# A change to a kernel

A Trainium2 kernel in Tile for eight cores. Each change is traced through the code before it is run; then its result is given, and at the end why.

## The inputs

From the reference program:

~~~python
kernel_name = 'mk_adaln_d1_jaxref_r8_604416'
~~~

The reference program's inputs, by name, type and shape, before any split over the cores:

~~~text
L0_attn_x: bfloat16 [32, 256, 128]
L0_attn_w_qkv: bfloat16 [384, 128]
L0_attn_b_qkv: bfloat16 [384]
L0_attn_w1_write: bfloat16 [64, 128]
L0_attn_w2_write: bfloat16 [64, 128]
L0_attn_w1_read: bfloat16 [64, 128]
L0_attn_w2_read: bfloat16 [64, 128]
L0_attn_w_out: bfloat16 [128, 128]
L0_attn_b_out: bfloat16 [128]
L0_attn_decay_logits: bfloat16 [16]
L0_attn_bias_scale: bfloat16 [16]
L0_ffn_Wg: bfloat16 [128, 8]
L0_ffn_W1: bfloat16 [8, 128, 256]
L0_ffn_W2: bfloat16 [8, 128, 256]
L0_ffn_W3: bfloat16 [8, 256, 128]
L0_c: bfloat16 [32, 128]
L0_wmod: bfloat16 [128, 768]
~~~

## The kernel

This version passes the check below.

~~~python
from concourse import mybir
import concourse.bass as bass
A = mybir.AluOpType
AF = mybir.ActivationFunctionType
AX = mybir.AxisListType
F = mybir.dt.float32
BF = mybir.dt.bfloat16
HF = mybir.dt.float16
SH = ("core_a", "core_b", "hbm")
def input_shard_spec():
    return {"L0_attn_x": (SH, None, None), "L0_c": (SH, None)}
def bcast(ap, axis, n):
    ap = ap.unsqueeze(axis)
    shape = list(ap.shape)
    shape[axis] = n
    return ap.to_broadcast(shape)
def kernel(tc, ins, outs):
    nc = tc.nc
    V, S, G, T = nc.vector, nc.scalar, nc.gpsimd, nc.tensor
    NB = 4
    x_d = ins["L0_attn_x"]
    out_v = outs[0].rearrange("(r b) (p n) d -> b p r (n d)", r=8, n=2)
    from contextlib import ExitStack
    with ExitStack() as es:
        cp = es.enter_context(tc.sbuf_pool(name="const", bufs=1))
        wk = es.enter_context(tc.sbuf_pool(name="work", bufs=2))
        big = es.enter_context(tc.sbuf_pool(name="big", bufs=3))
        dr = es.enter_context(tc.tile_pool(name="dram", bufs=1, space=bass.MemoryType.DRAM))
        ET = mybir.EngineType
        ms = es.enter_context(ExitStack())
        ms.enter_context(tc.manual_schedule(engines={ET.PE, ET.Activation, ET.DVE, ET.Pool, ET.SP}))
        x = cp.tile([128, NB, 2, 128], BF, name="x")
        def load_x(eng, b0, b1):
            eng.dma_start(out=x[:, b0:b1].rearrange("p b n d -> p b (n d)"), in_=x_d[b0:b1].rearrange("b (p n) d -> p b (n d)", n=2))
        c_sb = cp.tile([4, 128], BF, name="c_sb")
        wmod = cp.tile([128, 768], BF, name="wmod")
        wraw = cp.tile([128, 5, 128], BF, name="wraw")
        load_x(nc.sync, 0, 1)
        S.dma_start(out=c_sb[:], in_=ins["L0_c"][:, :])
        S.dma_start(out=wmod[:], in_=ins["L0_wmod"][:, :])
        S.preload_act_table_set("natural_log_exp_and_others")
        G.dma_start(out=wraw[:, 0:3, :], in_=ins["L0_attn_w_qkv"].rearrange("(s p) d -> p s d", p=128))
        for i, nm in enumerate(["w1_read", "w2_read", "w1_write", "w2_write"]):
            nc.sync.dma_start(out=wraw[64 * (i % 2):64 * (i % 2) + 64, 3 + i // 2, :], in_=ins["L0_attn_" + nm][:, :])
        bq = cp.tile([128, 384], BF, name="bq")
        V.memset(bq[:], 0.0)
        nc.sync.dma_start(out=bq[0:1, :], in_=ins["L0_attn_b_qkv"][:].unsqueeze(0))
        dl = cp.tile([128, 2, 16], BF, name="dl")
        nc.sync.dma_start(out=dl[:, 0, :], in_=ins["L0_attn_decay_logits"][:].partition_broadcast(128))
        nc.sync.dma_start(out=dl[:, 1, :], in_=ins["L0_attn_bias_scale"][:].partition_broadcast(128))
        load_x(nc.sync, 1, 4)
        woT = cp.tile([128, 128], BF, name="woT")
        nc.sync.dma_start_transpose(woT[:].unsqueeze(1), ins["L0_attn_w_out"][:, :])
        bout = cp.tile([1, 128], BF, name="bout")
        wg = cp.tile([128, 8], BF, name="wg")
        w1 = cp.tile([128, 8, 256], BF, name="w1")
        w2 = cp.tile([128, 8, 256], BF, name="w2")
        w3 = cp.tile([128, 8, 2, 128], BF, name="w3")
        gbo = cp.tile([128, NB, 128], HF, name="gbo")
        tieb = cp.tile([128, 8], F, name="tieb")
        mhalf = cp.tile([128, 2], F, name="mhalf")
        euler = cp.tile([128, 2], F, name="euler")
        nc.sync.dma_start(out=bout[:], in_=ins["L0_attn_b_out"][:].unsqueeze(0))
        nc.sync.dma_start(out=wg[:], in_=ins["L0_ffn_Wg"][:, :])
        nc.sync.dma_start(out=w3[:].rearrange("p e k d -> p (e k) d"), in_=ins["L0_ffn_W3"].rearrange("e (k p) d -> p (e k) d", p=128))
        ident = cp.tile([128, 128], BF, name="ident")
        G.memset(ident[:].bitcast(F), 0.0)
        G.affine_select(ident[:], ident[:], pattern=[[1, 128]], compare_op=A.not_equal, fill=1.0, base=0, channel_multiplier=-1)
        epst = cp.tile([128, 1], F, name="epst")
        V.memset(epst[:], 1e-5)
        onesb = cp.tile([128, 1], BF, name="onesb")
        V.memset(onesb[:], 1.0)
        row0 = cp.tile([128, 128], HF, name="row0")
        V.memset(row0[:], 0.0)
        V.memset(row0[0:1, :], 1.0)
        hT = [cp.tile([128, 257], HF, name=f"hT{b}") for b in range(NB)]
        for b in range(NB):
            V.memset(hT[b][:, 0:1], 0.0)
        identh = cp.tile([128, 128], HF, name="identh")
        K2 = [cp.tile([128, 8, 128], BF, name=f"K2_{i}") for i in range(2)]
        x1 = [cp.tile([128, 2, 128], F, name=f"x1_{b}") for b in range(NB)]
        h2T = [cp.tile([128, 256], HF, name=f"h2T{b}") for b in range(NB)]
        hw = [cp.tile([128, 8, 256], BF, name=f"hw{b}") for b in range(NB)]
        ys = [cp.tile([128, 256], BF, name=f"ys{b}") for b in range(NB)]
        ev = [cp.tile([128, 8, 256], BF, name=f"ev{b}") for b in range(NB)]
        WB = [cp.tile([128, 8, 256], BF, name=f"wb{i}") for i in range(2)]
        gab = cp.tile([128, NB, 2, 128], F, name="gab")
        wo = cp.tile([128, NB, 128], HF, name="wo")
        mod = cp.tile([128, 6, 4], F, name="mod")
        wqkvT = cp.tile([128, 384], BF, name="wqkvT")
        wl = cp.tile([128, 2, 2, 6, 16], BF, name="wl")
        fac = cp.tile([128, 2, 2, 16], F, name="fac")
        wmf = cp.tile([128, 2, 128], F, name="wmf")
        scT = cp.tile([128, 4], F, name="scT")
        scb = cp.tile([128, 4], BF, name="scb")
        rcs = cp.tile([128, NB + 1, 32], F, name="rcs")
        oki = cp.tile([1, 1], mybir.dt.int32, name="oki")
        with tc.psum_pool(name="psU", bufs=1) as pu, tc.psum_pool(name="psA", bufs=1) as ps:
            def mt(shape, dt, name, tag="p"):
                return ps.tile(shape, dt, name=name, tag=tag, bufs={"p": 2, "z": 1}[tag])
            def stats(src, mv, n):
                st = wk.tile([128, n, 6], F, name="st", bufs=3)
                for i in range(n):
                    V.bn_stats(st[:, i, :], src[:, i, :])
                for i in range(n):
                    V.bn_aggr(mv[:, i, :], st[:, i, :])
            xn = [cp.tile([128, 2, 128], HF, name=f"xn{b}") for b in range(NB)]
            mv1 = cp.tile([128, NB, 2, 2], F, name="mv1")
            rs1 = cp.tile([128, NB, 2], F, name="rs1")
            nm1 = cp.tile([128, NB, 2], F, name="nm1")
            def norm1(b0, b1, E):
                for b in range(b0, b1):
                    stats(x[:, b], mv1[:, b], 2)
                rs, nm = rs1[:, b0:b1].rearrange("p b n -> p (b n)"), nm1[:, b0:b1].rearrange("p b n -> p (b n)")
                mv = mv1[:, b0:b1].rearrange("p b n s -> p (b n) s")
                if b0:
                    yield
                S.activation(rs, mv[:, :, 1], AF.Ln, bias=epst[:])
                S.activation(rs, rs, AF.Exp, scale=-0.5)
                yield
                V.scalar_tensor_tensor(nm, mv[:, :, 0], -1.0, rs, op0=A.mult, op1=A.mult)
                for b in range(b0, b1):
                    for n in range(2):
                        E.tensor_scalar(xn[b][:, n, :], x[:, b, n, :], rs1[:, b, n:n + 1], nm1[:, b, n:n + 1], op0=A.mult, op1=A.add)
                yield
            ctp = mt([128, 4], BF, "ctp")
            T.transpose(ctp[:], c_sb[:], ident[0:4, 0:4])
            ce = cp.tile([128, 4], F, name="ce")
            S.activation(ce[:], ctp[:], AF.Exp, scale=-1.0)
            n0 = norm1(0, 1, V)
            next(n0)
            V.tensor_scalar_add(ce[:], ce[:], 1.0)
            V.reciprocal(ce[:], ce[:])
            V.tensor_tensor(scb[:], ctp[:], ce[:], op=A.mult)
            V.tensor_tensor(scT[:], ctp[:], ce[:], op=A.mult)
            next(n0)
            mp = mt([128, 6, 4], F, "mp", "z")
            for j in (0, 1, 3, 4):
                T.matmul(mp[:, j, :], lhsT=wmod[:, j * 128:(j + 1) * 128], rhs=scb[:], start=True, stop=True)
            tl = mt([128, 2, 128], BF, "tl")
            for i in range(2):
                T.transpose(tl[:, i, :], wraw[:, 3 + i, :], ident[:])
            mpv = mp[:].rearrange("p (a j) b -> p a j b", a=2)
            mov = mod[:].rearrange("p (a j) b -> p a j b", a=2)
            V.tensor_copy(mov[:, :, 0, :], mpv[:, :, 0, :])
            V.tensor_scalar_add(mov[:, :, 1, :], mpv[:, :, 1, :], 1.0)
            for rw in range(2):
                src = tl[:, rw, :].rearrange("p (w h c) -> p w c h", w=2, c=4)
                for w in range(2):
                    (S.copy if rw else V.tensor_copy)(wl[:, rw, w, 0:4, :], src[:, w])
                    (S.copy if rw else V.tensor_copy)(wl[:, rw, w, 4:6, :], src[:, w, 1:3, :])
            def w_qkv():
                tp = mt([128, 3, 128], BF, "tp", "z")
                for i in range(3):
                    T.transpose(tp[:, i, :], wraw[:, i, :], ident[:])
                S.mul(wqkvT[:, 0:128], tp[:, 0, :], 8 ** -0.5)
                S.copy(wqkvT[:, 128:384], tp[:, 1:3, :].rearrange("p a b -> p (a b)"))
            qtok = [cp.tile([128, 2, 2112], BF, name=f"qtok{i}") for i in range(2)]
            ktok = [cp.tile([128, 2, 8, 128], BF, name=f"ktok{i}") for i in range(2)]
            vtok = [cp.tile([128, 2, 16, 9], HF, name=f"vtok{b}") for b in range(NB)]
            msk = cp.tile([128, 2, 64], BF, name="msk")
            pos = cp.tile([128, 2], F, name="pos")
            G.iota(pos[:], pattern=[[128, 2]], base=-128, channel_multiplier=1, allow_small_or_imprecise_dtypes=True)
            def zero_tok(i):
                for kb in range(2):
                    G.memset(qtok[i][:, kb, 0:2048].rearrange("p (h x) -> p h x", x=128)[:, :, 0:64].bitcast(F), 0.0)
                    G.memset(ktok[i][:, kb, :, 0:64].bitcast(F), 0.0)
            def mask_tok(i, E, kbs=(0, 1)):
                cpy = S.copy if E is S else E.tensor_copy
                for kb in kbs:
                    cpy(qtok[i][:, kb, 0:2048].rearrange("p (h x) -> p h x", x=128)[:, :, 64:128], bcast(msk[:, 0], 1, 16))
                    cpy(ktok[i][:, kb, :, 64:128], bcast(msk[:, 1], 1, 8))
            G.memset(msk[:], 0.0)
            G.memset(msk[:, 1, 0:31], 1.0)
            G.affine_select(msk[:, 0, 0:31], msk[:, 0, 0:31], pattern=[[-4, 31]], compare_op=A.is_ge, fill=-1e36, base=-4, channel_multiplier=1)
            G.affine_select(msk[:, 1, 0:31], msk[:, 1, 0:31], pattern=[[-4, 31]], compare_op=A.is_ge, fill=0.0, base=-4, channel_multiplier=1)
            for j in range(4):
                G.affine_select(msk[:, 0, 31:63], msk[:, 0, 31:63], pattern=[[-4, 32]], compare_op=A.not_equal, fill=2.0 ** (-34 * (j - 2)), base=-j, channel_multiplier=1)
                G.affine_select(msk[:, 1, 31:63], msk[:, 1, 31:63], pattern=[[-4, 32]], compare_op=A.not_equal, fill=-2.0 ** (17 + 34 * (j - 2)), base=-j, channel_multiplier=1)
            zero_tok(0)
            for b in range(NB):
                G.memset(vtok[b][:, :, :, 8:9], 1.0)
            for i in range(2):
                G.memset(K2[i][64:128].rearrange("p i x -> p (i x)").bitcast(F), 0.0)
            lnd = cp.tile([128, 16], F, name="lnd")
            lnc = cp.tile([128, 16], F, name="lnc")
            arg = cp.tile([128, 2, 2, 16], F, name="arg")
            def decay():
                V.tensor_scalar_max(lnd[:], dl[:, 0, :], -40.0)
                S.activation(lnd[:], lnd[:], AF.Exp, scale=-1.0)
                S.activation(lnd[:], lnd[:], AF.Ln, bias=1.0)
                yield
                V.tensor_scalar_min(lnc[:], lnd[:], 0.51)
                yield
                for kb in range(2):
                    G.tensor_scalar(arg[:, kb, 0, :], lnc[:], pos[:, kb:kb + 1], -1.0, op0=A.mult, op1=A.mult)
                    G.tensor_scalar(arg[:, kb, 1, :], lnc[:], pos[:, kb:kb + 1], 1.0, op0=A.mult, op1=A.mult)
                S.activation(fac[:], arg[:], AF.Exp)
                yield
                V.tensor_tensor(fac[:, :, 0, :], fac[:, :, 0, :], bcast(dl[:, 1, :], 1, 2), op=A.mult)
                yield
            def guard_decay():
                G.tensor_scalar(rcs[:, NB, 0:16], lnd[:], 1e20 / 0.51, 1e-20, op0=A.mult, op1=A.add)
                G.tensor_copy(rcs[:, NB, 16:32], rcs[:, NB, 0:16])
            def late_setup():
                V.tensor_copy(identh[:], ident[:])
                G.memset(mhalf[:], -0.5)
                G.memset(euler[:], 2.718281828459045)
                G.iota(tieb[:], pattern=[[1, 8]], base=0, channel_multiplier=0, allow_small_or_imprecise_dtypes=True)
                G.tensor_scalar(tieb[:], tieb[:], -1e-6, 0.0, op0=A.mult, op1=A.add)
                G.memset(gbo[:].bitcast(F), 0.0)
                S.copy(wmf[:], wmod[:].rearrange("p (a j d) -> p a j d", a=2, j=3)[:, :, 2])
                yield
                gp = mt([4, 2, 128], F, "gp", "z")
                for i in range(2):
                    T.matmul(gp[:, i, :], lhsT=scT[:], rhs=wmf[:, i], start=True, stop=True)
                yield
                gm = cp.tile([4, 2, 128], F, name="gm")
                gs = cp.tile([4, 2, 128], F, name="gs")
                gv = cp.tile([4, 2, 128], F, name="gv")
                V.tensor_scalar(gs[:], gp[:], 0.0, 2.0, op0=A.is_ge, op1=A.mult)
                S.copy(gv[:], gp[:])
                V.scalar_tensor_tensor(gm[:], gv[:], -1.0, gv[:], op0=A.mult, op1=A.max)
                V.tensor_scalar_max(gm[:], gm[:], 0.25)
                V.scalar_tensor_tensor(gm[:], gs[:], -1.0, gm[:], op0=A.add, op1=A.mult)
                yield
                gd = dr.tile([4, 256], F, name="gd")
                G.dma_start(out=gd[:], in_=gm[:].rearrange("b a d -> b (a d)"))
                for _ in range(2):
                    yield
                G.dma_start(out=gab[:].rearrange("p b a d -> p (b a d)"), in_=gd[:].rearrange("b x -> (b x)").partition_broadcast(128))
                for _ in range(3):
                    yield
                G.tensor_tensor(gbo[0:1], gab[0:1, :, 0, :], bcast(bout[:], 1, NB), op=A.mult)
                V.tensor_tensor(wo[:], gab[:, :, 0, :], bcast(woT[:], 1, NB), op=A.mult)
                yield
            res = {}
            def q_(v, o):
                return v[..., o:o + 8]
            def proj(b, kb, P, qkv, tag):
                cur = hT[b][:, 1 + 128 * kb:129 + 128 * kb]
                prv = hT[b][:, 128 * kb:128 + 128 * kb]
                pb = mt([128, 2, 6, 2, 16], F, "pb", tag)
                pbv = pb[:].rearrange("p w c r h -> p (w c) r h")
                T.matmul(pbv[:, :, 0, :], lhsT=cur, rhs=wl[:, 0].rearrange("p w c h -> p (w c h)"), start=True, stop=True)
                T.matmul(pbv[:, 6:12, 1, :], lhsT=cur, rhs=wl[:, 1, 1].rearrange("p c h -> p (c h)"), start=True, stop=True)
                T.matmul(pbv[:, 0:6, 1, :], lhsT=prv, rhs=wl[:, 1, 0].rearrange("p c h -> p (c h)"), start=True, stop=True)
                S.copy(P[:].rearrange("p w c k r h -> p (w c) k (r h)")[:, :, kb, :], pbv.rearrange("p w r h -> p w (r h)"))
                pa = mt([128, 384], F, "pa", tag)
                T.matmul(pa[:], lhsT=cur, rhs=wqkvT[:], start=True, stop=False)
                T.matmul(pa[:], lhsT=row0[:], rhs=bq[:], start=False, stop=True)
                if kb == 0:
                    V.tensor_copy(qkv[:, kb, :], pa[:])
                else:
                    S.copy(qkv[:, kb, :], pa[:])
            def phase_p(b):
                E = V
                xp = mt([128, 256], F, "xp")
                xpv = xp[:].rearrange("p (q n) -> p n q", n=2)
                for n in range(2):
                    T.matmul(xpv[:, n, :], lhsT=xn[b][:, n, :], rhs=ident[:], start=True, stop=True)
                if b == 0:
                    w_qkv()
                yield
                V.tensor_scalar(hT[b][:, 1:257], xp[:], mod[:, 1, b:b + 1], mod[:, 0, b:b + 1], op0=A.mult, op1=A.add)
                if b == 0:
                    V.tensor_scalar_mul(bq[0:1, 0:128], bq[0:1, 0:128], 8 ** -0.5)
                yield
                q, k, v = qtok[b % 2], ktok[b % 2], vtok[b]
                P = wk.tile([128, 2, 6, 2, 2, 16], BF, name="P")
                qkv = wk.tile([128, 2, 384], F, name="qkv")
                qv = q[:].rearrange("p k (w y) -> p k w y", w=2)[:, :, :, 0:1024].rearrange("p k w (i x) -> p k w i x", x=128)
                kv = k[:, :, :, 0:64].rearrange("p k i (w x) -> p k w i x", w=2)
                q5 = qkv[:, :, 0:128].rearrange("p k (w i e) -> p k w i e", w=2, e=8)
                k5 = qkv[:, :, 128:256].rearrange("p k (w i e) -> p k w i e", w=2, e=8)
                def split(kb, what="hl"):
                    cpy = S.copy if b == 0 and kb == 1 else G.tensor_copy
                    if "h" in what:
                        for w in range(2):
                            cpy(qv[:, kb, w, :, 0:16].rearrange("p i (r e) -> p i r e", r=2), bcast(q5[:, kb, w], 2, 2))
                            cpy(kv[:, kb, w].rearrange("p i (r e) -> p i r e", r=4)[:, :, 0:3:2, :], bcast(k5[:, kb, w], 2, 2))
                    if "l" not in what:
                        return
                    G.tensor_tensor(q_(qv[:, kb], 16), q5[:, kb], q_(qv[:, kb], 0), op=A.subtract)
                    G.tensor_tensor(q_(kv[:, kb], 8), k5[:, kb], q_(kv[:, kb], 0), op=A.subtract)
                for kb in range(2):
                    proj(b, kb, P, qkv, "p")
                    yield
                p1 = P[:, 0].rearrange("p c k r h -> p c (k r h)")
                p2 = P[:, 1].rearrange("p c k r h -> p c (k r h)")
                L = wk.tile([128, 6, 64], BF, name="L")
                Y = wk.tile([128, 6, 64], BF, name="Y")
                split(0)
                V.tensor_tensor(Y[:, 0:3], p1[:, 1:4], bcast(p2[:, 0], 1, 3), op=A.mult)
                V.tensor_tensor(Y[:, 3:6], p1[:, 3:6], p2[:, 2:5], op=A.mult)
                V.tensor_tensor(L[:, 0:3], bcast(p1[:, 0], 1, 3), p2[:, 1:4], op=A.mult)
                V.tensor_tensor(L[:, 3:6], p1[:, 2:5], p2[:, 3:6], op=A.mult)
                yield
                V.tensor_tensor(L[:], L[:], Y[:], op=A.subtract)
                V.tensor_tensor(Y[:], L[:], L[:], op=A.mult)
                split(1, "hl" if b else "h")
                yield
                if b == 0:
                    split(1, "l")
                ss = wk.tile([128, 64], F, name="ss")
                V.tensor_reduce(ss[:], Y[:].rearrange("p c m -> p m c"), axis=AX.X, op=A.add)
                V.tensor_scalar_max(ss[:], ss[:], 1e-24)
                yield
                S.activation(ss[:], ss[:], AF.Ln)
                S.activation(ss[:], ss[:], AF.Exp, scale=-0.5)
                qk = wk.tile([128, 2, 16, 8], F, name="qk")
                qf = qkv[:, :, 0:128].rearrange("p k (h e) -> p k h e", e=8)
                kf = qkv[:, :, 128:256].rearrange("p k (h e) -> p k h e", e=8)
                V.tensor_tensor(qk[:], qf, kf, op=A.mult)
                yield
                g = wk.tile([128, 2, 2, 16], F, name="g")
                V.tensor_tensor(g[:].rearrange("p k r h -> p (k r h)"), ss[:], fac[:].rearrange("p k r h -> p (k r h)"), op=A.mult)
                Lv = L[:].rearrange("p c (k r w i) -> p k r w i c", k=2, r=2, w=2)
                gv_ = g[:].rearrange("p k r (w i) -> p k r w i", w=2)
                Q = wk.tile([128, 2, 16, 128], BF, name="Q", bufs=3)
                K = wk.tile([128, 2, 8, 128], BF, name="K", bufs=3)
                vd = wk.tile([128, 32, 9], BF, name="vd")
                res[b] = (Q, K, vd)
                for kb in range(2):
                    V.tensor_tensor(kv[:, kb, :, :, 24:27], Lv[:, kb, 1, :, :, 3:6], bcast(gv_[:, kb, 1], 3, 3), op=A.mult)
                    V.tensor_tensor(kv[:, kb, :, :, 27:30], Lv[:, kb, 1, :, :, 0:3], bcast(gv_[:, kb, 1], 3, 3), op=A.mult)
                    V.tensor_tensor(qv[:, kb, :, :, 24:30], Lv[:, kb, 0], bcast(gv_[:, kb, 0], 3, 6), op=A.mult)
                nc.sync.dma_start_transpose(K[:, 0], k[:, 0].rearrange("p i x -> p (i x)"))
                nc.sync.dma_start_transpose(Q[:, 0, 0:8], q[:, 0, 0:1024])
                nc.sync.dma_start_transpose(Q[:, 0, 8:16], q[:, 0, 1024:2048])
                nc.sync.dma_start_transpose(Q[:, 1], q[:, 1, 0:2048])
                nc.sync.dma_start_transpose(K[:, 1], k[:, 1].rearrange("p i x -> p (i x)"))
                yield
                pd = wk.tile([128, 32], F, name="pd")
                V.tensor_reduce(pd[:], qk[:].rearrange("p k h e -> p (k h) e"), axis=AX.X, op=A.add)
                V.tensor_scalar(pd[:], pd[:], -80.0, 80.0, op0=A.max, op1=A.min)
                V.tensor_copy(v[:, :, :, 0:8], qkv[:, :, 256:384].rearrange("p k (h e) -> p k h e", e=8))
                yield
                S.activation(pd[:], pd[:], AF.Exp)
                yield
                G.tensor_tensor(vd[:], v[:].rearrange("p k h e -> p (k h) e"), bcast(pd[:], 2, 9), op=A.mult)
                yield
                V.tensor_copy(K2[b % 2][0:64], K[0:64, 0])
                yield
            TY = ((0, 0), (0, 1), (1, 1))
            su, pt = {}, {}
            def a_su(s):
                b, ty, h0 = s // 6, s % 6 // 2, 8 * (s % 2)
                Q, K, vd = res[b]
                kb, qb = TY[ty]
                ks = K2[b % 2] if ty == 1 else K[:, kb]
                u = su[s] = pu.tile([128, 8, 128], F, name="su", offset=4096 * (s % 2))
                for m in range(8):
                    T.matmul(u[:, m, :], lhsT=ks[:, m, :], rhs=Q[:, qb, h0 + m, :], start=m % 4 == 0, stop=m % 4 == 3, skip_group_check=True)
            def a_exp(s):
                p = pt[s] = big.tile([128, 8, 128], BF, name="pt", bufs=4)
                S.activation(p[:].rearrange("p m q -> p (m q)"), su.pop(s)[:].rearrange("p m q -> p (m q)"), AF.Exp)
            def a_pv(s):
                b, ty, h0 = s // 6, s % 6 // 2, 8 * (s % 2)
                kb, qb = TY[ty]
                if s % 6 == 0:
                    vd = res[b][2]
                    op = res[b, "op"] = ps.tile([128, 2, 16, 9], F, name="op", tag="op", bufs=1)
                    T.matmul(op[:].rearrange("p k h e -> p (k h e)"), lhsT=ident[:], rhs=vd[:].rearrange("p m e -> p (m e)"), start=True, stop=False, skip_group_check=True)
                op, p = res[b, "op"], pt.pop(s)
                for m in range(8):
                    T.matmul(op[:, qb, h0 + m, :], lhsT=p[:, m, :], rhs=vtok[b][:, kb, h0 + m, :], start=False, stop=s % 6 == 5 and m == 7, skip_group_check=True)
            def phase_z(b):
                op = res[b, "op"]
                om = op[:].rearrange("p k h e -> p (k h) e")
                rc = rcs[:, b]
                V.reciprocal(rc, om[:, :, 8])
                o = wk.tile([128, 2, 128], HF, name="o")
                V.tensor_tensor(o[:].rearrange("p k (h e) -> p (k h) e", e=8), om[:, :, 0:8], bcast(rc, 2, 8), op=A.mult)
                yield
                to = mt([128, 2, 128], HF, "to", "z")
                for kb in range(2):
                    T.transpose(to[:, kb, :], o[:, kb, :], identh[:])
                oT = wk.tile([128, 256], HF, name="oT")
                V.tensor_copy(oT[:], to[:].rearrange("p k t -> p (k t)"))
                yield
                wp = mt([128, 2, 128], F, "wp", "z")
                for n in range(2):
                    T.matmul(wp[:, n, :], lhsT=row0[:], rhs=gbo[:, b, :], start=True, stop=False)
                    T.matmul(wp[:, n, :], lhsT=oT[:].rearrange("p (q n) -> p n q", n=2)[:, n, :], rhs=wo[:, b, :], start=False, stop=True)
                V.tensor_tensor(x1[b][:], wp[:], x[:, b], op=A.add)
                mv = wk.tile([128, 2, 2], F, name="mv")
                rs = wk.tile([128, 2], F, name="rs")
                nm = wk.tile([128, 2], F, name="nm")
                stats(x1[b], mv, 2)
                yield
                if b < NB - 1:
                    S.activation(rs[:], mv[:, :, 1], AF.Ln, bias=epst[:])
                    S.activation(rs[:], rs[:], AF.Exp, scale=-0.5)
                else:
                    G.tensor_scalar(rs[:], mv[:, :, 1], 1.0, 1e-5, op0=A.mult, op1=A.add)
                    G.tensor_tensor(rs[:], rs[:], mhalf[:], op=A.pow)
                V.scalar_tensor_tensor(nm[:], mv[:, :, 0], -1.0, rs[:], op0=A.mult, op1=A.mult)
                xn2 = wk.tile([128, 2, 128], HF, name="xn2")
                for n in range(2):
                    V.tensor_scalar(xn2[:, n, :], x1[b][:, n, :], rs[:, n:n + 1], nm[:, n:n + 1], op0=A.mult, op1=A.add)
                yield
                th = mt([128, 2, 128], HF, "th", "z")
                for n in range(2):
                    T.transpose(th[:, n, :], xn2[:, n, :], identh[:])
                V.tensor_scalar(h2T[b][:], th[:].rearrange("p n t -> p (n t)"), mod[:, 4, b:b + 1], mod[:, 3, b:b + 1], op0=A.mult, op1=A.add)
                yield
                lp = mt([128, 2, 8], F, "lp", "z")
                for n in range(2):
                    T.matmul(lp[:, n, :], lhsT=h2T[b][:, 128 * n:128 * n + 128], rhs=wg[:], start=True, stop=True)
                lg = wk.tile([128, 2, 8], F, name="lg")
                V.tensor_tensor(lg[:], lp[:], bcast(tieb[:], 1, 2), op=A.add)
                mx = wk.tile([128, 2, 8], F, name="mx")
                for n in range(2):
                    V.max(mx[:, n, :], lg[:, n, :])
                ed = wk.tile([128, 2], F, name="ed")
                V.tensor_tensor(ed[:], mx[:, :, 1], mx[:, :, 0], op=A.subtract)
                yield
                if b < NB - 1:
                    S.activation(ed[:], ed[:], AF.Exp)
                else:
                    G.tensor_tensor(ed[:], euler[:], ed[:], op=A.pow)
                k1 = wk.tile([128, 2, 8], F, name="k1")
                k2 = wk.tile([128, 2, 8], F, name="k2")
                V.tensor_tensor(k2[:], lg[:], mx[:, :, 1:2].to_broadcast([128, 2, 8]), op=A.is_ge)
                V.tensor_tensor(k1[:], lg[:], mx[:, :, 0:1].to_broadcast([128, 2, 8]), op=A.is_ge)
                wt = wk.tile([128, 3, 2], F, name="wt")
                V.tensor_scalar_add(wt[:, 0], ed[:], 1.0)
                V.reciprocal(wt[:, 0], wt[:, 0])
                V.tensor_tensor(wt[:, 1], ed[:], wt[:, 0], op=A.mult)
                V.tensor_tensor(wt[:, 2], wt[:, 0], wt[:, 1], op=A.subtract)
                cw = wk.tile([128, 2, 8], BF, name="cw")
                V.tensor_tensor(k2[:], k2[:], bcast(wt[:, 1], 2, 8), op=A.mult)
                V.tensor_tensor(k1[:], k1[:], bcast(wt[:, 2], 2, 8), op=A.mult)
                V.tensor_tensor(cw[:], k1[:], k2[:], op=A.add)
                yield
                tcw = mt([8, 2, 128], BF, "tcw", "z")
                for n in range(2):
                    T.transpose(tcw[:, n, :], cw[:, n, :], ident[:])
                cwT = wk.tile([8, 256], BF, name="cwT")
                V.tensor_copy(cwT[:], tcw[:].rearrange("p n t -> p (n t)"))
                cd = dr.tile([8, 256], BF, name=f"cd{b}")
                nc.sync.dma_start(out=cd[:], in_=cwT[:])
                for _ in range(3):
                    yield
                wb = WB[b % 2]
                nc.sync.dma_start(out=wb[:].rearrange("p e t -> p (e t)"), in_=cd[:].rearrange("e t -> (e t)").partition_broadcast(128))
                res[b, "wb"] = wb
                if b < NB - 1:
                    for _ in range(4):
                        yield
                    scale_h(b)
                    yield
            def scale_h(b):
                G.tensor_tensor(hw[b][:], res[b, "wb"][:], bcast(h2T[b][:], 1, 8), op=A.mult)
            M, U = {}, {}
            H = [[cp.tile([128, 2, 256], BF, name=f"{nm}{i}") for nm in ("silu", "hh")] for i in range(3)]
            def m_uv(j):
                if j < 2:
                    U[j] = pu.tile([128, 2, 256], F, name="u", offset=4096 * j), pu.tile([128, 2, 256], F, name="v", offset=4096 * j + 2048)
                uv(j, *U[j % 2])
            def uv(j, u, v):
                b, e = j // 8, j % 8
                for m in range(2):
                    T.matmul(u[:, m, :], lhsT=w1[:, e, 128 * m:128 * m + 128], rhs=h2T[b][:], start=True, stop=True)
                for m in range(2):
                    T.matmul(v[:, m, :], lhsT=w2[:, e, 128 * m:128 * m + 128], rhs=hw[b][:, e, :], start=True, stop=True)
            def m_act(j):
                act(*U[j % 2], *H[j % 3])
            def act(u, v, sl, hh):
                S.activation(sl[:], u[:], AF.Silu)
                V.tensor_tensor(hh[:], sl[:], v[:], op=A.mult)
            def m_y(j):
                b, e = j // 8, j % 8
                if j == 0:
                    M["y", b] = mt([128, 2, 128], F, "yp")
                mm_y(j, M["y", b % 2], H[j % 3][1])
            def mm_y(j, yp, hh):
                e = j % 8
                for m in range(2):
                    for n in range(2):
                        T.matmul(yp[:, n, :], lhsT=hh[:, m, 128 * n:128 * n + 128], rhs=w3[:, e, m, :], start=(e == 0 and n == 0 and m == 0), stop=(e == 7 and m == 1), skip_group_check=True)
            def m_out(b):
                yt = wk.tile([128, 2, 128], F, name="yt")
                V.tensor_tensor(yt[:], M["y", b % 2][:], bcast(gab[:, b, 1, :], 1, 2), op=A.mult)
                (V if b == NB - 1 else G).tensor_tensor(ys[b][:].rearrange("p (n d) -> p n d", n=2), yt[:], x1[b][:], op=A.add)
            def m_slot(j, last):
                if j + 1 <= last:
                    m_uv(j + 1)
                if j >= 1:
                    m_y(j - 1)
                if j <= last:
                    m_act(j)
                if j % 8 == 0 and j:
                    m_out(j // 8 - 1)
            def fallback():
                with tc.sbuf_pool(name="fb", bufs=1) as fp:
                    dm = fp.tile([128, 256], F, name="dm")
                    past = fp.tile([128, 256], F, name="past")
                    neg = fp.tile([128, 256], F, name="neg")
                    G.iota(dm[:], pattern=[[-1, 256]], base=128, channel_multiplier=1, allow_small_or_imprecise_dtypes=True)
                    V.tensor_scalar(past[:], dm[:], 0.0, None, op0=A.is_gt)
                    V.tensor_scalar(neg[:], dm[:], 0.0, -1e30, op0=A.is_lt, op1=A.mult)
                    V.tensor_scalar_max(dm[:], dm[:], 0.0)
                    lf = fp.tile([128, 16], F, name="lf")
                    la = fp.tile([128, 16], F, name="la")
                    V.tensor_scalar_mul(lf[:], dl[:, 0, :], -1.0)
                    V.tensor_tensor(la[:], lf[:], dl[:, 0, :], op=A.max)
                    S.activation(la[:], la[:], AF.Exp, scale=-1.0)
                    S.activation(la[:], la[:], AF.Ln, bias=1.0)
                    V.scalar_tensor_tensor(lf[:], lf[:], 0.0, la[:], op0=A.max, op1=A.add)
                    zr = fp.tile([128, 288], BF, name="zr")
                    G.memset(zr[:], 0.0)
                    for i in range(2):
                        G.memset(qtok[i][:], 0.0)
                    G.memset(ktok[0][:], 0.0)
                    k = ktok[0]
                    qs, ql = [t_[:].rearrange("p k (w y) -> p k w y", w=2)[:, :, :, 0:1024].rearrange("p k w (i x) -> p k w i x", x=128) for t_ in qtok]
                    kv = k[:, :, :, 0:64].rearrange("p k i (w x) -> p k w i x", w=2)
                    for b in range(NB):
                        fb_attn(b, fp, dm, past, neg, lf, zr, qs, ql, kv)
                        for _ in phase_z(b):
                            pass
                    scale_h(NB - 1)
                    for j in range(8):
                        uv(j, *U[1])
                        act(*U[1], *H[j % 3])
                        if j < 7:
                            mm_y(j, M["y", 0], H[j % 3][1])
                    uv(8, *U[0])
            def fb_attn(b, fp, dm, past, neg, lf, zr, qs, ql, kv):
                P = wk.tile([128, 2, 6, 2, 2, 16], BF, name="P")
                qkv = wk.tile([128, 2, 384], F, name="qkv")
                q5 = qkv[:, :, 0:128].rearrange("p k (w i e) -> p k w i e", w=2, e=8)
                k5 = qkv[:, :, 128:256].rearrange("p k (w i e) -> p k w i e", w=2, e=8)
                for kb in range(2):
                    proj(b, kb, P, qkv, "z")
                    for r in range(2):
                        V.tensor_copy(q_(qs[:, kb], 8 * r), q5[:, kb])
                        V.tensor_copy(q_(kv[:, kb], 16 * r), k5[:, kb])
                    V.tensor_tensor(q_(qs[:, kb], 16), q5[:, kb], q_(qs[:, kb], 0), op=A.subtract)
                    V.tensor_tensor(q_(kv[:, kb], 8), k5[:, kb], q_(kv[:, kb], 0), op=A.subtract)
                p1 = P[:, 0].rearrange("p c k r h -> p c (k r h)")
                p2 = P[:, 1].rearrange("p c k r h -> p c (k r h)")
                L = wk.tile([128, 6, 64], BF, name="L")
                Y = wk.tile([128, 6, 64], BF, name="Y")
                V.tensor_tensor(Y[:, 0:3], p1[:, 1:4], bcast(p2[:, 0], 1, 3), op=A.mult)
                V.tensor_tensor(Y[:, 3:6], p1[:, 3:6], p2[:, 2:5], op=A.mult)
                V.tensor_tensor(L[:, 0:3], bcast(p1[:, 0], 1, 3), p2[:, 1:4], op=A.mult)
                V.tensor_tensor(L[:, 3:6], p1[:, 2:5], p2[:, 3:6], op=A.mult)
                V.tensor_tensor(L[:], L[:], Y[:], op=A.subtract)
                V.tensor_tensor(Y[:], L[:], L[:], op=A.mult)
                ss = wk.tile([128, 64], F, name="ss")
                V.tensor_reduce(ss[:], Y[:].rearrange("p c m -> p m c"), axis=AX.X, op=A.add)
                V.tensor_scalar_max(ss[:], ss[:], 1e-24)
                S.activation(ss[:], ss[:], AF.Ln)
                S.activation(ss[:], ss[:], AF.Exp, scale=-0.5)
                g4 = ss[:].rearrange("p (k r h) -> p k r h", k=2, r=2)
                V.tensor_tensor(g4[:, :, 0, :], g4[:, :, 0, :], bcast(dl[:, 1, :], 1, 2), op=A.mult)
                Lv = L[:].rearrange("p c (k r w i) -> p k r w i c", k=2, r=2, w=2)
                gv_ = g4.rearrange("p k r (w i) -> p k r w i", w=2)
                for kb in range(2):
                    V.tensor_tensor(kv[:, kb, :, :, 24:27], Lv[:, kb, 1, :, :, 3:6], bcast(gv_[:, kb, 1], 3, 3), op=A.mult)
                    V.tensor_tensor(kv[:, kb, :, :, 27:30], Lv[:, kb, 1, :, :, 0:3], bcast(gv_[:, kb, 1], 3, 3), op=A.mult)
                    V.tensor_tensor(ql[:, kb, :, :, 24:30], Lv[:, kb, 0], bcast(gv_[:, kb, 0], 3, 6), op=A.mult)
                QS = wk.tile([128, 2, 16, 128], BF, name="Q", bufs=3)
                QL = wk.tile([128, 2, 16, 128], BF, name="Q", bufs=3)
                K = wk.tile([128, 2, 8, 128], BF, name="K", bufs=3)
                for kb in range(2):
                    for dst, t_, w in ((K, ktok[0][:, kb].rearrange("p i x -> p (i x)"), 0), (QS, qtok[0][:, kb], 0), (QS, qtok[0][:, kb], 1), (QL, qtok[1][:, kb], 0), (QL, qtok[1][:, kb], 1)):
                        tz = mt([128, 8, 128], BF, "tz", "z")
                        for i in range(8):
                            T.transpose(tz[:, i, :], t_[:, 1024 * w + 128 * i:1024 * w + 128 * i + 128], ident[:])
                        V.tensor_copy(dst[:, kb, 8 * w:8 * w + 8, :], tz[:])
                op = res[b, "op"] = ps.tile([128, 2, 16, 9], F, name="op", tag="op", bufs=1)
                T.matmul(op[:].rearrange("p k h e -> p (k h e)"), lhsT=ident[:], rhs=zr[:], start=True, stop=False, skip_group_check=True)
                for qb in range(2):
                    j0 = 128 - 128 * qb
                    for h0 in range(0, 16, 2):
                        sd, si = U[1]
                        for m in range(2):
                            for kb in range(qb + 1):
                                j = j0 + 128 * kb
                                T.matmul(sd[:, m, j:j + 128], lhsT=QS[:, qb, h0 + m, :], rhs=K[:, kb, (h0 + m) % 8, :], start=True, stop=True)
                                T.matmul(si[:, m, j:j + 128], lhsT=QL[:, qb, h0 + m, :], rhs=K[:, kb, (h0 + m) % 8, :], start=True, stop=True)
                        W = fp.tile([128, 2, 256], F, name="W")
                        lt = fp.tile([128, 2, 256], F, name="lt")
                        pr = fp.tile([128, 2, 256], BF, name="pr")
                        mx = fp.tile([128, 2], F, name="mxf")
                        n = 256 - j0
                        for m in range(2):
                            V.tensor_scalar(W[:, m, j0:], dm[:, j0:], lf[:, h0 + m:h0 + m + 1], None, op0=A.mult)
                        S.activation(W[:, :, j0:], W[:, :, j0:], AF.Exp, scale=-1.0)
                        V.tensor_tensor(W[:, :, j0:], W[:, :, j0:], bcast(past[:, j0:], 1, 2), op=A.mult)
                        V.tensor_tensor(lt[:, :, j0:], W[:, :, j0:], si[:, :, j0:], op=A.mult)
                        V.tensor_tensor(lt[:, :, j0:], lt[:, :, j0:], sd[:, :, j0:], op=A.add)
                        V.tensor_tensor(lt[:, :, j0:], lt[:, :, j0:], bcast(neg[:, j0:], 1, 2), op=A.add)
                        V.tensor_reduce(mx[:], lt[:, :, j0:], axis=AX.X, op=A.max)
                        V.tensor_tensor(lt[:, :, j0:], lt[:, :, j0:], bcast(mx[:], 2, n), op=A.subtract)
                        S.activation(pr[:, :, j0:], lt[:, :, j0:], AF.Exp)
                        tz = mt([128, 2, 2, 128], BF, "tz", "z")
                        pT = fp.tile([128, 2, 2, 128], BF, name="pT")
                        for m in range(2):
                            for kb in range(qb + 1):
                                T.transpose(tz[:, m, kb, :], pr[:, m, j0 + 128 * kb:j0 + 128 * kb + 128], ident[:])
                        V.tensor_copy(pT[:, :, 0:qb + 1, :], tz[:, :, 0:qb + 1, :])
                        for m in range(2):
                            for kb in range(qb + 1):
                                T.matmul(op[:, qb, h0 + m, :], lhsT=pT[:, m, kb, :], rhs=vtok[b][:, kb, h0 + m, :], start=False, stop=qb == 1 and h0 == 14 and m == 1 and kb == 1, skip_group_check=True)
            bg = []
            def advance(g_):
                if next(g_, 0) == 0:
                    bg.remove(g_)
            def step():
                for g_ in list(bg):
                    advance(g_)
            ET = mybir.EngineType
            start = {0: [phase_p(2)], 1: [norm1(3, 4, G)], 4: [phase_p(3)], 6: [phase_z(0)], 12: [phase_z(1)], 18: [phase_z(2)], 24: [phase_z(3)]}
            p0, p1 = phase_p(0), phase_p(1)
            dec, n1, n2 = decay(), norm1(1, 2, G), norm1(2, 3, G)
            ls = late_setup()
            zero_tok(1)
            def run(*items):
                for g_ in items:
                    if isinstance(g_, tuple):
                        g_[0](*g_[1:])
                    else:
                        next(g_)
            run(p0, p0, (mask_tok, 0, V), p0, p0, dec, n1, p0, p0, n1, dec, dec, p0, n1, p0, dec, p1, p0, (mask_tok, 1, S, (0,)), p1, p0, p1, p0, p0, n2, ls,
                (mask_tok, 1, S, (1,)), p1, n2, p1, (a_su, 0), n2, p1, ls)
            pre = {0: (p0, p1), 1: (p1, ls)}
            bg += [p1, ls]
            for t in range(25):
                if t < 23:
                    a_su(t + 1)
                if t >= 1:
                    a_pv(t - 1)
                if t < 24:
                    a_exp(t)
                bg[0:0] = start.get(t, [])
                if t in pre:
                    run(*pre[t])
                for g_ in list(bg):
                    if t not in pre or g_ not in (p1, ls):
                        advance(g_)
                if t == 9:
                    guard_decay()
                if t == 12:
                    nc.sync.dma_start(out=w1[:], in_=ins["L0_ffn_W1"].rearrange("e d h -> d e h"))
                    nc.sync.dma_start(out=w2[:], in_=ins["L0_ffn_W2"].rearrange("e d h -> d e h"))
            def guard_count():
                yield
                yield
                cl = wk.tile([128, NB + 1, 32], F, name="cl", bufs=1)
                okt = wk.tile([128, NB + 1, 32], BF, name="okt", bufs=1)
                V.tensor_scalar(cl[:], rcs[:], 1e-34, 1e20, op0=A.max, op1=A.min)
                V.tensor_tensor(okt[:], cl[:], rcs[:], op=A.is_equal)
                yield
                cnt = ps.tile([1, (NB + 1) * 32], F, name="cnt", tag="op", bufs=1)
                T.matmul(cnt[:], lhsT=onesb[:], rhs=okt[:].rearrange("p b h -> p (b h)"), start=True, stop=True)
                cs = wk.tile([1, 1], F, name="cs")
                V.tensor_reduce(cs[:], cnt[:], axis=AX.X, op=A.add)
                V.tensor_scalar(oki[:], cs[:], -1.0, float(128 * (NB + 1) * 32), op0=A.mult, op1=A.add)
                yield
            bg.append(guard_count())
            m_uv(0)
            M["y", 1] = mt([128, 2, 128], F, "yp")
            for j in range(8):
                m_slot(j, 8)
                step()
            while bg:
                step()
            bad = nc.values_load(oki[:], min_val=0, max_val=128 * (NB + 1) * 32)
            ms.close()
            with tc.collective(replica_groups=[list(range(8))], shared_outs=[e[:] for e in ev], sems=NB) as cc:
                def send(b):
                    cc.remote_dma_broadcast_einops(ev[b][:], ys[b][:], remote_sem=cc.sems[b], repeat="R p f -> S p R f")
                def rest(redo):
                    if redo:
                        fallback()
                    for j in range(8, 33):
                        m_slot(j, 31)
                        if j % 8 == 0:
                            send(j // 8 - 1)
                        if j == 8 and not redo:
                            scale_h(NB - 1)
                at_if = dict(M)
                with tc.If(bad != 0, preferred_fallthrough_block=False) as cmp:
                    with tc.manual_schedule(engines={ET.PE, ET.Activation, ET.DVE}):
                        rest(True)
                M.clear()
                M.update(at_if)
                with cmp.Else():
                    with tc.manual_schedule(engines={ET.PE, ET.Activation, ET.DVE}):
                        rest(False)
                for b in range(NB):
                    cc.wait_inc(cc.sems[b], 16, acquire=[ev[b][:]])
                    nc.sync.dma_start(out=out_v[b], in_=ev[b][:])
~~~

## The check

Each version is built for the chip and then run in the instruction-level simulator with its race detector on. The run must end, and the outputs must be finite and agree with the reference within bounds. A version can fail by a data race, a semaphore race, a deadlock, NaN or inf, wrong values, a read of memory that it has not written, or a refusal by the build. The simulator fills memory that was never written with NaN and refuses most reads of bytes that still belong to an earlier tile. Tile gives a tile its slot at its first write; tiles of one tag take their slots in the order in which the code first writes them, while other ready work may be reordered; a deadlock over slots is found when the kernel is built.

## Change 1, to the kernel above

~~~diff
--- before.py
+++ after.py
@@ -615,7 +615,7 @@
                 for g_ in list(bg):
                     advance(g_)
             ET = mybir.EngineType
-            start = {0: [phase_p(2)], 1: [norm1(3, 4, G)], 4: [phase_p(3)], 6: [phase_z(0)], 12: [phase_z(1)], 18: [phase_z(2)], 24: [phase_z(3)]}
+            start = {0: [phase_p(2)], 2: [norm1(3, 4, G)], 5: [phase_p(3)], 6: [phase_z(0)], 12: [phase_z(1)], 18: [phase_z(2)], 24: [phase_z(3)]}
             p0, p1 = phase_p(0), phase_p(1)
             dec, n1, n2 = decay(), norm1(1, 2, G), norm1(2, 3, G)
             ls = late_setup()
@@ -628,7 +628,7 @@
                         next(g_)
             run(p0, p0, (mask_tok, 0, V), p0, p0, dec, n1, p0, p0, n1, dec, dec, p0, n1, p0, dec, p1, p0, (mask_tok, 1, S, (0,)), p1, p0, p1, p0, p0, n2, ls,
                 (mask_tok, 1, S, (1,)), p1, n2, p1, (a_su, 0), n2, p1, ls)
-            pre = {0: (p0, p1), 1: (p1, ls)}
+            pre = {0: (p0, p1, p1), 1: (p1, ls)}
             bg += [p1, ls]
             for t in range(25):
                 if t < 23:
~~~

### Trace

1. Hunk 1: in `start`, `norm1(3, 4, G)` moves from key 1 to 2 and `phase_p(3)` from key 4 to 5. It touches the timing of xn[3], rs1/nm1/mv1 slice 3, hT[3], qtok[1], ktok[1], K2[1], PSUM tag "p", the work tags and Q/K (bufs=3). Hunk 2: `pre[0]` becomes `(p0, p1, p1)`, so p1 runs one step earlier from t=0 on. It touches ss, qk, g, pd, vd, Q, K, K2[1], vtok[1].

2. Stages of `phase_p`, by yield: 1 xp, 2 hT, 3 and 4 proj, 5 L/Y, 6 split(1), 7 ss, 8 Ln/Exp and qk, 9 g and five transposing DMAs, 10 pd and v, 11 Exp, 12 vd, 13 K2. A fourteenth call ends it.

3. The `run(...)` list gives p0 12 calls, p1 6 and ls 2. At t=0, p0 does stage 13 (`K2[0]`), and p1 does 7 and now 8. t=1 gives 9, t=2 10, t=3 11, t=4 12, t=5 13, and the call at t=6 returns 0 so `bg.remove` fires. The old schedule was one trip later each time. p1 is in `bg` only once, and t=0 and t=1 skip it in the loop, so there is no extra call.

4. Does p1 reach a stage before its inputs exist? Stage 8 reads ss, written in stage 7 immediately before, by VectorE for ScalarE. Tile tracks that dependency. Stage 9 reads `fac`, whose last write is the fourth `dec` in the list, before the loop. q and k of slot 1 get `mask_tok(1, S, ...)` and split(0)/split(1) inside the list. All producers are emitted earlier.

5. Consumers of batch 1: a_su(6) is issued at t=5, and K and Q are now filled by DMAs issued at t=1. a_pv(6) at t=7 needs vd and vtok[1], from t=4 and t=2. a_su(8) at t=7 needs K2[1], from t=5. Earlier writes only widen the margin.

6. Could an early write hit live data? K2[1] before p1 holds only the setup zeroing of partitions 64-127; the copy writes `[0:64]`. vd has two slots: p0 first, p1 second, so p1's write evicts nothing. Q and K slots are 0 for p0 and 1 for p1. Clean.

7. Batch 3 now: norm1 with b0=3 has three yields, at t=2 (stats), t=3 (Ln/Exp), t=4 (xn[3]). `phase_p(3)` stage 1 at t=5 reads xn[3], written the trip before. The distance is the same as the old 1, 2, 3 then 4.

8. p3 then does hT[3] at t=6, proj at 7 and 8, split from t=9, DMAs at t=13, v at 14, Exp at 15, vd at 16, K2[1] at 17. Is that too late anywhere? a_su(18) is issued at t=17, after the DMAs of t=13. a_pv(18) comes at t=19, after vd at 16. a_su(20), which reads K2[1], is issued at t=19, after t=17. Two trips remain there, and a_su precedes background work within a trip, so t=17 truly precedes it.

9. Reuse by p3: Q/K slot 0 belonged to p0, last read by a_su(5) at t=4; written at 13. K2[1] was last read by a_su(9) at t=8. qtok[1]/ktok[1] were last read by p1's DMAs, issued at t=1, and are rewritten at t=9. qkv of p1 was last read in stage 10 at t=2, and p3 takes it at t=7. vd of p1 was last read by a_pv(6) at t=7, rewritten at 16. Each reader is emitted before its evicting write, so slot waits point backward only.

10. PSUM tag "p" has two slots. p2 holds xp over t=0-1 and does proj at 2, 3; p3 holds xp over t=5-6 and does proj at 7, 8. They no longer touch even adjacent trips, and p1's proj ended in the list. phase_z and late_setup use tag "z", whose order is unchanged.

11. Is a queue cycle possible? At t=0 VectorE gets K2[0], which waits for p0's DMA already queued on SP, then p1's ss and qk, which need nothing from PE at t≥1. PE's a_su(2) waits on K2[0]. SP's transposes at t=1 wait on VectorE and GpSimd work emitted earlier. The Trainium skill warns about transposes on different streams; here all are `nc.sync`, one stream. No cycle forms.

12. The st tag (bufs=3): batch 3 stats at t=2, next phase_z(0) stats at t=8, same order as before. No shapes, operands or space change.

13. Nothing found. The riskiest access is a_su(20)'s read of K2[1], closed by p3's `V.tensor_copy(K2[b % 2][0:64], K[0:64, 0])` at t=17 against issue at t=19. A pass is forecast.

Verdict before the run: it passes the check (chance of passing: 95 in 100).

### Result

The version passed the check.

## Why change 1 passed

A near version read memory that it had not written, or went out of bounds:

~~~text
concourse.bass_interp.WorkerFailure: Worker process crashed during simulation: 1 (exit code 1), 2 (exit code 1), 3 (exit code 1), 4 (exit code 1), 5 (exit code 1), 6 (exit code 1), 7 (exit code 1), 8 (exit code 1)
Worker 1 raised RuntimeError: Attempt to read data for sbuf tensor xn3_206 (id: 69) accessed memory that's uninitialized
(The other workers' errors are in this exception's `raised`, and on stderr.)
~~~

From that version to this one:

~~~diff
--- before.py
+++ after.py
@@ -616,5 +616,5 @@
                     advance(g_)
             ET = mybir.EngineType
-            start = {0: [phase_p(2)], 2: [norm1(3, 4, G)], 4: [phase_p(3)], 6: [phase_z(0)], 12: [phase_z(1)], 18: [phase_z(2)], 24: [phase_z(3)]}
+            start = {0: [phase_p(2)], 2: [norm1(3, 4, G)], 5: [phase_p(3)], 6: [phase_z(0)], 12: [phase_z(1)], 18: [phase_z(2)], 24: [phase_z(3)]}
             p0, p1 = phase_p(0), phase_p(1)
             dec, n1, n2 = decay(), norm1(1, 2, G), norm1(2, 3, G)
~~~

The place closest to breaking is `xn[3]`, written by `norm1(3, 4, G)` and read by the first stage of `phase_p(3)`: `T.matmul(xpv[:, n, :], lhsT=xn[b][:, n, :], ...)`. With b0=3, norm1 writes `xn` only in its third call, after the yields behind the statistics and behind the Ln/Exp. Started at t=2, it writes at t=4. The key `5: [phase_p(3)]` puts the read at t=5, one trip after the write.

The near version keeps norm1 at 2 and has `4: [phase_p(3)]`. At t=4, `bg[0:0] = start.get(t, [])` puts the new generator in front of norm1, and `for g_ in list(bg)` advances it first. The matmul is therefore emitted before the writes of `xn3`. Tile orders a read only behind writes already emitted, so no wait can save it, and the message names `xn3_206` as uninitialized. The order of emission is read from the printed code, and the message bears it out.

The extra `p1` in `pre[0]` runs stage 8 after stage 7 of the same generator, with its inputs emitted earlier, and p1 then stays one trip ahead.

On a chip. No chip run of this version is shown, and a pass in the simulator leaves that open.

The trace in hindsight. The forecast was right. Step 7 decided it: statistics at t=2, Ln/Exp at 3, `xn[3]` at 4, read at 5. It did not state that `bg[0:0]` makes a newcomer run ahead of norm1 within a trip, which is why equal trips would fail. Step 13 ranks wrongly: "The riskiest access is a_su(20)'s read of K2[1]". That read is issued at t=19 against a write at t=17, two trips; `xn[3]` has one trip, and the near version shows it is the access that breaks. The stage counts (p0 12 calls, p1 6, ls 2) and the reuse trips recount correctly. The pass settles the doubts of steps 9 and 11 about reuse and a queue cycle in the simulator only; no step rested on left-out lines. Step 11 leaves ScalarE out of its list: the transposes at t=1 also read the columns that `mask_tok(1, S, ...)` writes, but those copies are emitted in the `run(...)` list, so its conclusion stands.

To carry over. When generators advanced in turn are restarted at other trips, count the calls until the producer emits its write, and check where a new generator enters the list: inserted at the front, it runs before a producer whose writing call falls in the same trip.
